# A change to a kernel

A Trainium2 kernel in Tile for eight cores. Each change is traced through the code before it is run; then its result is given, and at the end why.

## The inputs

From the reference program:

~~~python
kernel_name = 'mk_flamingo_gated_d1_seqx_r4_1e13eb'
~~~

The reference program's inputs, by name, type and shape, before any split over the cores:

~~~text
x: bfloat16 [2, 1024, 256]
ctx_1024: bfloat16 [2, 77, 256]
g_xattn: bfloat16 [1]
g_ffn: bfloat16 [1]
L0_xattn_Wq: bfloat16 [256, 512]
L0_xattn_Wk: bfloat16 [256, 512]
L0_xattn_Wv: bfloat16 [256, 512]
L0_xattn_Wo: bfloat16 [512, 256]
L0_xattn_bo: bfloat16 [256]
L0_ffn_w1: bfloat16 [1024, 256]
L0_ffn_b1: bfloat16 [1024]
L0_ffn_w2: bfloat16 [256, 1024]
L0_ffn_b2: bfloat16 [256]
~~~

## The kernel

This version passes the check below.

~~~python
from concourse import bass, mybir
from concourse.libnrt import PhysicalAddress, get_dma_mask_from_physical, logical_to_physical_core_id
BF = mybir.dt.bfloat16
F16 = mybir.dt.float16
F32 = mybir.dt.float32
ALU = mybir.AluOpType
ACT = mybir.ActivationFunctionType
AX = mybir.AxisListType
ENG = mybir.EngineType
GROUPS = [list(range(8))]
MAGIC = 12582912.0
EPS = 1e-5
N_ENG = 8
def input_shard_spec():
    return {
        "x": ("core_a", ("core_b", "hbm"), None),
        "ctx_1024": ("core_a", None, None),
        "L0_ffn_w1": (("core_a", "core_b", "hbm"), None),
        "L0_ffn_w2": (None, ("core_a", "core_b", "hbm")),
    }
def route_to_first(arm):
    rank = arm.logical % 8
    me = logical_to_physical_core_id(arm.logical % 128, arm.node_id_4 & 1, trn_type="TRN2")
    first = logical_to_physical_core_id((arm.logical - rank) % 128, arm.node_id_4 & 1, trn_type="TRN2")
    free = get_dma_mask_from_physical(me, first)
    engines = [e for e in range(16) if free >> e & 1][:N_ENG]
    assert len(engines) == N_ENG
    to = PhysicalAddress.from_phys(first)
    assert to.rid == arm.pa.rid
    return rank, to.pnc, arm.pa.rid, sum(1 << e for e in engines)
def kernel(tc, ins, outs):
    nc = tc.nc
    out = outs[0]
    x, ctx = ins["x"], ins["ctx_1024"]
    wq, wk, wv, wo = (ins["L0_xattn_" + n] for n in ("Wq", "Wk", "Wv", "Wo"))
    bo, w1, b1, w2, b2 = (ins[n] for n in ("L0_xattn_bo", "L0_ffn_w1", "L0_ffn_b1", "L0_ffn_w2", "L0_ffn_b2"))
    gx, gf = ins["g_xattn"], ins["g_ffn"]
    M, MP = 77, 80
    with (
        tc.tile_pool(name="sb", bufs=1) as sb,
        tc.tile_pool(name="ps", bufs=1, space=bass.MemoryType.PSUM) as ps,
    ):
        def T(shape, dt, name):
            return sb.tile(shape, dt, name=name)
        def B(bank, shape, dt, name):
            return ps.tile(shape, dt, name=name, tag=f"b{bank}")
        x_sb = T([128, 2, 256], BF, "x_sb")
        ctx_sb = T([MP, 256], BF, "ctx_sb")
        wq_sb, wk_sb, wv_sb = (T([128, 2, 512], BF, n) for n in ("wq_sb", "wk_sb", "wv_sb"))
        wo_sb = T([128, 4, 256], BF, "wo_sb")
        w1_sb = T([128, 256], BF, "w1_sb")
        w2_sb = T([128, 2, 128], BF, "w2_sb")
        g_sb = T([128, 2], BF, "g_sb")
        b1_sb = T([8, 128], BF, "b1_sb")
        bo_sb = T([1, 256], BF, "bo_sb")
        b2_sb = T([1, 256], BF, "b2_sb")
        nc.sync.dma_start(out=x_sb[:], in_=x[0].rearrange("(p t) d -> p t d", t=2))
        nc.scalar.dma_start(out=ctx_sb[0:M], in_=ctx[0])
        nc.sync.dma_start(out=wk_sb[:], in_=wk.rearrange("(k p) i -> p k i", p=128))
        nc.scalar.dma_start(out=ctx_sb[M:MP], in_=ctx[0, 0:MP - M])
        nc.sync.dma_start(out=wq_sb[:], in_=wq.rearrange("(k p) i -> p k i", p=128))
        nc.scalar.dma_start(out=w1_sb[:], in_=w1[:, :])
        nc.sync.dma_start(out=w2_sb[:], in_=w2.rearrange("(t p) h -> p t h", p=128))
        nc.scalar.preload_act_table_set("natural_log_exp_and_others")
        nc.sync.dma_start(out=wv_sb[:], in_=wv.rearrange("(k p) i -> p k i", p=128))
        nc.sync.dma_start(out=wo_sb[:], in_=wo.rearrange("(k p) d -> p k d", p=128))
        nc.sync.dma_start(out=b1_sb[:], in_=b1.rearrange("(r f) -> r f", r=8))
        nc.sync.dma_start(out=g_sb[:, 0:1], in_=gx[None, :].broadcast_to([128, 1]))
        nc.sync.dma_start(out=g_sb[:, 1:2], in_=gf[None, :].broadcast_to([128, 1]))
        nc.sync.dma_start(out=bo_sb[:], in_=bo[None, :])
        nc.sync.dma_start(out=b2_sb[:], in_=b2[None, :])
        ident = T([128, 128], BF, "ident")
        nc.gpsimd.memset(ident[:], 0.0)
        nc.gpsimd.affine_select(out=ident[:], in_=ident[:], pattern=[[-1, 128]], compare_op=ALU.not_equal, fill=1.0, base=0, channel_multiplier=1)
        onesb = T([128, 128], BF, "onesb")
        one16 = T([128, 1], F16, "one16")
        neg12 = T([128, 128], F16, "neg12")
        n8192 = T([128, 128], BF, "n8192")
        eps_t = T([128, 1], F32, "eps_t")
        eps2_t = T([128, 1], F32, "eps2_t")
        kb = T([128, 4, 5, 32], BF, "kb")
        vb = T([128, 4, 5, 32], BF, "vb")
        bog = T([128, 256], BF, "bog")
        b2c = T([128, 256], BF, "b2c")
        nc.vector.memset(onesb[:], 1.0)
        nc.vector.memset(eps_t[:], EPS)
        nc.vector.memset(eps2_t[:], EPS / 256.0)
        nc.vector.memset(kb[:], 0.0)
        nc.vector.memset(one16[:], 1.0)
        nc.vector.memset(neg12[:], -12.0)
        nc.vector.memset(vb[:], 0.0)
        nc.vector.memset(n8192[:], -8192.0)
        negi = T([128, 128], BF, "negi")
        nc.gpsimd.memset(negi[:], 0.0)
        nc.gpsimd.affine_select(out=negi[:], in_=negi[:], pattern=[[-1, 128]], compare_op=ALU.not_equal, fill=-1.0, base=0, channel_multiplier=1)
        ident16 = T([128, 128], F16, "ident16")
        nc.gpsimd.tensor_copy(ident16[:], ident[:])
        same = T([128, 8, 16], BF, "same")
        nc.gpsimd.affine_select(out=same[:], in_=onesb[:].rearrange("p (h j) -> p h j", h=8), pattern=[[-16, 8], [0, 16]], compare_op=ALU.is_ge, fill=0.0, base=0, channel_multiplier=1)
        nc.gpsimd.affine_select(out=same[:], in_=same[:], pattern=[[16, 8], [0, 16]], compare_op=ALU.is_ge, fill=0.0, base=15, channel_multiplier=-1)
        same4 = T([128, 8, 16], BF, "same4")
        nc.gpsimd.affine_select(out=same4[:], in_=same[:], pattern=[[16, 8], [0, 16]], compare_op=ALU.is_ge, fill=0.0, base=M - 65, channel_multiplier=-1)
        nc.gpsimd.memset(bog[:], 0.0)
        nc.gpsimd.memset(b2c[:], 0.0)
        wall = T([128, 8, 512], BF, "wall")
        yall = [T([128, 8, 256], BF, f"yall{t}") for t in range(2)]
        mine = T([128, 512], BF, "mine")
        y_sb = [T([128, 256], BF, f"y_sb{t}") for t in range(2)]
        xn = [T([128, 256], BF, f"xn{t}") for t in range(2)]
        xnT = [T([128, 2, 128], BF, f"xnT{t}") for t in range(2)]
        qT = [T([128, 4, 128], BF, f"qT{t}") for t in range(2)]
        ctxT = T([128, 2, MP], BF, "ctxT")
        vw = T([128, 5, 256], BF, "vw")
        w1T = wall[:, :, 0:256].rearrange("p r (k o) -> p r k o", k=2)
        w2T = wall[:, :, 256:512]
        st = T([128, 2, 6], F32, "st")
        mv = T([128, 2, 2], F32, "mv")
        rs1 = T([128, 2], F32, "rs1")
        mx = [T([128, 8], BF, f"mx{t}") for t in range(2)]
        mxb = [T([128, 128], BF, f"mxb{t}") for t in range(2)]
        e = [T([128, 5, 128], BF, f"e{t}") for t in range(2)]
        pT = [T([128, 5, 128], BF, f"pT{t}") for t in range(2)]
        rl = [T([128, 128], F32, f"rl{t}") for t in range(2)]
        rr = [T([128, 128], BF, f"rr{t}") for t in range(2)]
        x2c = [T([128, 256], F32, f"x2c{t}") for t in range(2)]
        xq = [T([128, 256], F16, f"xq{t}") for t in range(2)]
        xqT = [T([128, 2, 128], BF, f"xqT{t}") for t in range(2)]
        hr = [T([128, 512], BF, f"hr{t}") for t in range(2)]
        hq = [T([128, 8, 128], BF, f"hq{t}") for t in range(2)]
        mm = nc.tensor.matmul
        with (
            tc.collective(replica_groups=GROUPS, shared_outs=[wall[:], yall[0][:], yall[1][:]], sems=3) as cc,
            tc.manual_schedule(engines={ENG.PE, ENG.DVE, ENG.Activation}),
        ):
            def filler(bank, name):
                w = B(bank, [128, 512], F32, name)
                def fill(n, cols=128):
                    rhs = onesb[:].unsqueeze(1).broadcast_to([128, cols // 128, 128])
                    for _ in range(n):
                        mm(w[:, 0:cols], onesb[:], rhs, start=True, stop=True)
                return fill
            fill = filler(7, "warmA")
            fill(5, 512)
            nc.vector.bn_stats(st[:, 0, :], x_sb[:, 0, :])
            nc.vector.bn_aggr(mv[:, 0, :], st[:, 0, :])
            nc.vector.bn_stats(st[:, 1, :], x_sb[:, 1, :])
            nc.vector.bn_aggr(mv[:, 1, :], st[:, 1, :])
            ctxT_ps = B(1, [128, 2, MP], BF, "ctxT_ps")
            for k in range(2):
                nc.tensor.transpose(ctxT_ps[:, k, :], ctx_sb[:, k * 128:(k + 1) * 128], ident[0:MP, 0:MP])
            fill(8)
            nc.scalar.copy(ctxT[:], ctxT_ps[:])
            for t in range(2):
                nc.scalar.activation(rs1[:, t:t + 1], mv[:, t, 1:2], ACT.Ln, bias=eps_t[:])
                nc.scalar.activation(rs1[:, t:t + 1], rs1[:, t:t + 1], ACT.Exp, scale=-0.5)
                nc.vector.tensor_scalar(xn[t][:], x_sb[:, t, :], mv[:, t, 0:1], rs1[:, t:t + 1], ALU.subtract, ALU.mult)
            kT_ps = B(0, [128, 4, 5, 16], F32, "kT_ps")
            for m in range(4):
                for k in range(2):
                    mm(kT_ps[:, m], wk_sb[:, k, m * 128:(m + 1) * 128], ctxT[:, k, :], start=k == 0, stop=k == 1)
            xnT_ps = [None, None]
            for t in range(2):
                xnT_ps[t] = B(2 + t, [128, 2, 128], BF, f"xnT_ps{t}")
                for k in range(2):
                    nc.tensor.transpose(xnT_ps[t][:, k, :], xn[t][:, k * 128:(k + 1) * 128], ident[:])
                fill(4)
            nc.scalar.copy(xnT[0][:], xnT_ps[0][:])
            nc.vector.tensor_copy(xnT[1][:], xnT_ps[1][:])
            nc.scalar.copy(kb[64:128, :, :, 16:32], kT_ps[64:128])
            nc.vector.tensor_copy(kb[0:64, :, :, 0:16], kT_ps[0:64])
            for t in range(2):
                for half in range(2):
                    q_ps = B(4 + 2 * t + half, [128, 2, 128], F32, f"q_ps{t}{half}")
                    for i in range(2):
                        m = 2 * half + i
                        for k in range(2):
                            mm(q_ps[:, i, :], wq_sb[:, k, m * 128:(m + 1) * 128], xnT[t][:, k], start=k == 0, stop=k == 1)
                    if half == 0:
                        nc.scalar.mul(qT[t][:, 0:2, :], q_ps[:], 0.125)
                    else:
                        nc.vector.tensor_scalar(qT[t][:, 2:4, :], q_ps[:], 0.125, None, ALU.mult)
            fill = filler(7, "warmB")
            s_bank = ((1, 2), (3, 0))
            s_ps = [[None, None], [None, None]]
            sT_ps = [B(4, [128, 4, 128], F32, "sT_ps0"), B(6, [128, 4, 128], F32, "sT_ps1")]
            sT4_ps = B(5, [128, 2, 128], F32, "sT4_ps")
            def sT(t, c):
                return sT_ps[t][:, c, :] if c < 4 else sT4_ps[:, t, :]
            def scores(t):
                for half in range(2):
                    s_ps[t][half] = B(s_bank[t][half], [128, 2, 5, 2, 16], F32, f"s_ps{t}{half}")
                    for i in range(2):
                        mm(s_ps[t][half][:, i], qT[t][:, 2 * half + i, :], kb[:, 2 * half + i].rearrange("p c z -> p (c z)"), start=True, stop=True)
            def scores_T(t):
                for c in range(5):
                    for m in range(4):
                        mm(sT(t, c)[32 * m:32 * m + 32], kb[:, m, c, :], qT[t][:, m, :], start=c in (0, 4), stop=False)
            def maxima(t):
                for half in range(2):
                    nc.vector.tensor_reduce(
                        mx[t][:, 4 * half:4 * half + 4].rearrange("p (m s) -> p m s", m=2),
                        s_ps[t][half][:].rearrange("p m c s j -> p m s c j"), axis=AX.XY, op=ALU.max)
                nc.vector.tensor_copy(mxb[t][:].rearrange("p (h j) -> p h j", h=8), mx[t][:].unsqueeze(2).broadcast_to([128, 8, 16]))
            def less_max(t):
                for c in range(5):
                    mm(sT(t, c), mxb[t][:], negi[:], start=False, stop=c >= 3)
            def exps(t):
                nc.scalar.activation(e[t][:, 0:4, :], sT_ps[t][:], ACT.Exp)
                nc.scalar.activation(e[t][:, 4, :], sT4_ps[:, t, :], ACT.Exp)
            def sums(t, bank):
                sm_ps = B(bank, [128, 128], F32, f"sm_ps{t}")
                for c in range(5):
                    mm(sm_ps[:], (same if c < 4 else same4)[:].rearrange("p h j -> p (h j)"), e[t][:, c, :], start=c == 0, stop=c == 4)
                nc.scalar.activation(rl[t][:], sm_ps[:], ACT.Ln)
                nc.scalar.activation(rr[t][:], rl[t][:], ACT.Exp, scale=-1.0)
            def normalise(t):
                nc.vector.tensor_tensor(pT[t][:], e[t][:], rr[t][:].unsqueeze(1).broadcast_to([128, 5, 128]), ALU.mult)
            scores(0)
            scores_T(0)
            maxima(0)
            scores(1)
            wa = T([128, 512], BF, "wa")
            wr = T([128, 512], F16, "wr")
            nc.vector.tensor_scalar(wa[:, 0:256], w1_sb[:], 64.0, 127.0, ALU.mult, ALU.min)
            nc.vector.tensor_scalar(wa[:, 256:512], w2_sb[:].rearrange("p t h -> p (t h)"), 64.0, 127.0, ALU.mult, ALU.min)
            nc.vector.tensor_scalar(wr[:], wa[:], -128.0, 1536.0, ALU.max, ALU.add)
            fill(4)
            less_max(0)
            exps(0)
            scores_T(1)
            maxima(1)
            wT_ps = B(1, [128, 512], F32, "wT_ps")
            mm(wT_ps[:], neg12[:], one16[:].broadcast_to([128, 512]), start=True, stop=False)
            for k in range(4):
                mm(wT_ps[:, k * 128:(k + 1) * 128], wr[:, k * 128:(k + 1) * 128], ident16[:], start=False, stop=k == 3)
            b1_ps = B(2, [128, 8], F32, "b1_ps")
            mm(b1_ps[:], b1_sb[:], ident[0:8, 0:8], start=True, stop=True)
            sums(0, 3)
            nc.scalar.copy(mine[:], wT_ps[:])
            inc = cc.remote_dma_broadcast_einops(wall[:], mine[:], remote_sem=cc.sems[0], repeat="R p f -> S p R f")
            cc.wait_inc(cc.sems[0], inc, acquire=[wall[:]])
            less_max(1)
            exps(1)
            vT_ps = B(0, [128, 4, 5, 16], F32, "vT_ps")
            for m in range(4):
                for k in range(2):
                    mm(vT_ps[:, m], wv_sb[:, k, m * 128:(m + 1) * 128], ctxT[:, k, :], start=k == 0, stop=k == 1)
            nc.vector.tensor_copy(vb[0:64, :, 0:4, 0:16], vT_ps[0:64, :, 0:4])
            nc.vector.tensor_copy(vb[0:64, :, 4, 0:M - 64], vT_ps[0:64, :, 4, 0:M - 64])
            tg = T([128, 2], F32, "tg")
            nc.scalar.activation(tg[:], g_sb[:], ACT.Exp, scale=2.0)
            nc.vector.tensor_scalar(tg[:], tg[:], 1.0, None, ALU.add)
            nc.vector.reciprocal(tg[:], tg[:])
            nc.vector.tensor_scalar(tg[:], tg[:], -2.0, 1.0, ALU.mult, ALU.add)
            sf = T([128, 1], F32, "sf")
            nc.vector.tensor_scalar(bog[0:1, :], bo_sb[:], tg[0:1, 0:1], None, ALU.mult)
            nc.vector.tensor_scalar(sf[:], tg[:, 1:2], 1.0 / 65536.0, None, ALU.mult)
            normalise(0)
            nc.scalar.copy(vb[64:128, :, 0:4, 16:32], vT_ps[64:128, :, 0:4])
            nc.scalar.copy(vb[64:128, :, 4, 16:M - 48], vT_ps[64:128, :, 4, 0:M - 64])
            b1a = T([128, 8], F32, "b1a")
            b1c = T([128, 8], F16, "b1c")
            b2a = T([1, 256], BF, "b2a")
            b2r = T([1, 256], F16, "b2r")
            nc.vector.tensor_scalar(b1a[:], b1_ps[:], 64.0, 127.0, ALU.mult, ALU.min)
            nc.vector.tensor_scalar(b2a[:], b2_sb[:], 64.0, 127.0, ALU.mult, ALU.min)
            nc.vector.tensor_scalar(b1a[:], b1a[:], -128.0, MAGIC, ALU.max, ALU.add)
            nc.vector.tensor_scalar(b2r[:], b2a[:], -128.0, 1536.0, ALU.max, ALU.add)
            nc.vector.tensor_scalar(b1a[:], b1a[:], MAGIC, 16.0, ALU.subtract, ALU.mult)
            nc.vector.tensor_scalar(b2c[0:1, :], b2r[:], 1536.0, 1024.0, ALU.subtract, ALU.mult)
            nc.vector.tensor_scalar(b1c[:], b1a[:], 8192.0, None, ALU.add)
            vw_bank = (1, 2, 3)
            for g in range(3):
                cs = range(2 * g, min(2 * g + 2, 5))
                vw_ps = B(vw_bank[g], [128, 2, 256], F32, f"vw_ps{g}")
                for i, c in enumerate(cs):
                    for m in range(4):
                        mm(vw_ps[32 * m:32 * m + 32, i, :], vb[:, m, c, :], wo_sb[:, m, :], start=i == 0, stop=c == cs[-1])
                n = len(cs)
                nc.scalar.mul(vw[:, 2 * g:2 * g + n, :], vw_ps[:, 0:n, :], tg[:, 0:1])
                if g == 0:
                    sums(1, 0)
                    normalise(1)
            x2_ps = [B(4, [128, 256], F32, "x2_ps0"), B(6, [128, 256], F32, "x2_ps1")]
            st2 = [T([128, 6], F32, f"st2{t}") for t in range(2)]
            mv2 = [T([128, 2], F32, f"mv2{t}") for t in range(2)]
            rs2 = [T([128, 1], F32, f"rs2{t}") for t in range(2)]
            xc = [T([128, 256], F32, f"xc{t}") for t in range(2)]
            xqT_ps = [None, None]
            def x2(t):
                mm(x2_ps[t][:], ident[:], x_sb[:, t, :], start=True, stop=False)
                mm(x2_ps[t][:], onesb[:], bog[:], start=False, stop=False)
                for c in range(5):
                    mm(x2_ps[t][:], pT[t][:, c, :], vw[:, c, :], start=False, stop=c == 4)
            def ln2(t):
                nc.vector.bn_stats(st2[t][:], x2_ps[t][:])
                nc.vector.bn_aggr(mv2[t][:], st2[t][:])
                nc.scalar.activation(rs2[t][:], mv2[t][:, 1:2], ACT.Ln, bias=eps2_t[:], scale=1.0 / 256.0)
                nc.scalar.activation(rs2[t][:], rs2[t][:], ACT.Exp, scale=-0.5)
                nc.vector.tensor_scalar(xc[t][:], x2_ps[t][:], mv2[t][:, 0:1], None, ALU.subtract)
                nc.scalar.copy(x2c[t][:], x2_ps[t][:])
            def quant(t):
                nc.vector.tensor_scalar(xq[t][:], xc[t][:], rs2[t][:], 1536.0, ALU.mult, ALU.add)
            def xqT_mm(t):
                xqT_ps[t] = B(2 + t, [128, 2, 128], F32, f"xqT_ps{t}")
                mm(xqT_ps[t][:].rearrange("p k r -> p (k r)"), neg12[:], one16[:].broadcast_to([128, 256]), start=True, stop=False)
                for k in range(2):
                    mm(xqT_ps[t][:, k, :], xq[t][:, k * 128:(k + 1) * 128], ident16[:], start=False, stop=k == 1)
            def xqT_ev(t):
                nc.vector.tensor_scalar(xqT[t][:], xqT_ps[t][:], -128.0, 127.0, ALU.max, ALU.min)
            h_bank = ((0, 5), (1, 2))
            h_ps = [[None, None], [None, None]]
            def bias1(t):
                for b in range(2):
                    h_ps[t][b] = B(h_bank[t][b], [128, 4, 128], F32, f"h_ps{t}{b}")
                    mm(h_ps[t][b][:], ident16[:], b1c[:, 4 * b:4 * b + 4].unsqueeze(2).broadcast_to([128, 4, 128]), start=True, stop=False)
            def ffn1(t):
                for b in range(2):
                    for i in range(4):
                        for k in range(2):
                            mm(h_ps[t][b][:, i, :], w1T[:, 4 * b + i, k, :], xqT[t][:, k, :], start=False, stop=i == 3 and k == 1)
            def relu(t):
                nc.scalar.copy(hr[t][:], h_ps[t][0][:].rearrange("p r n -> p (r n)"))
                nc.vector.tensor_scalar(hq[t][:, 4:8, :], h_ps[t][1][:], 8192.0, 16320.0, ALU.max, ALU.min)
                nc.vector.tensor_scalar(hq[t][:, 0:4, :].rearrange("p r n -> p (r n)"), hr[t][:], 8192.0, 16320.0, ALU.max, ALU.min)
            y_ps = [None, None]
            def ffn2(t):
                y_ps[t] = B((4, 6)[t], [128, 256], F32, f"y_ps{t}")
                for i, r in enumerate((4, 5, 6, 7, 0, 1, 2, 3)):
                    mm(y_ps[t][:], hq[t][:, r, :], w2T[:, r, :], start=i == 0, stop=i == 7)
            def y_out(t):
                nc.vector.scalar_tensor_tensor(y_sb[t][:], y_ps[t][:], sf[:], x2c[t][:], ALU.mult, ALU.add)
            x2(0)
            ln2(0)
            bias1(0)
            quant(0)
            x2(1)
            cr_ps = B(1, [128, 256], F32, "cr_ps")
            mm(cr_ps[:], onesb[:], b2c[:], start=True, stop=False)
            for r in range(8):
                mm(cr_ps[:], n8192[:], w2T[:, r, :], start=False, stop=r == 7)
            crs = T([128, 256], F32, "crs")
            xqT_mm(0)
            xqT_ev(0)
            nc.scalar.mul(crs[:], cr_ps[:], sf[:])
            nc.gpsimd.tensor_tensor(x2c[0][:], x2c[0][:], crs[:], ALU.add)
            ln2(1)
            nc.gpsimd.tensor_tensor(x2c[1][:], x2c[1][:], crs[:], ALU.add)
            fill(4)
            ffn1(0)
            quant(1)
            xqT_mm(1)
            relu(0)
            xqT_ev(1)
            bias1(1)
            ffn1(1)
            ffn2(0)
            relu(1)
            y_out(0)
            ffn2(1)
            y_out(1)
            outv = out[:, :, :].rearrange("b n d -> (b n) d").rearrange("(r p t) d -> t p r d", r=8, t=2)
            for t in range(2):
                for arm in tc.SwitchCoreId([ENG.Pool, ENG.SP], n=512):
                    rank, pnc, rid, mask = route_to_first(arm)
                    if rank:
                        cc.remote_dma(yall[t][:, rank, :], y_sb[t][:], remote_sem=cc.sems[1 + t], pid=pnc, routing_id=rid, dma_engine_mask=mask)
                    else:
                        nc.sync.dma_start(out=outv[t, :, 0, :], in_=y_sb[t][:])
                        cc.wait_inc(cc.sems[1 + t], 7 * N_ENG, acquire=[yall[t][:]])
                        nc.sync.dma_start(out=outv[t, :, 1:8, :], in_=yall[t][:, 1:8, :])
~~~

## The check

Each version is built for the chip and then run in the instruction-level simulator with its race detector on. The run must end, and the outputs must be finite and agree with the reference within bounds. A version can fail by a data race, a semaphore race, a deadlock, NaN or inf, wrong values, a read of memory that it has not written, or a refusal by the build. The simulator fills memory that was never written with NaN and refuses most reads of bytes that still belong to an earlier tile. Tile gives a tile its slot at its first write; tiles of one tag take their slots in the order in which the code first writes them, while other ready work may be reordered; a deadlock over slots is found when the kernel is built.

## Change 1, to the kernel above

~~~diff
--- before.py
+++ after.py
@@ -45,7 +45,7 @@
         def B(bank, shape, dt, name):
             return ps.tile(shape, dt, name=name, tag=f"b{bank}")
         x_sb = T([128, 2, 256], BF, "x_sb")
-        ctx_sb = T([MP, 256], BF, "ctx_sb")
+        ctx_sb = T([M, 256], BF, "ctx_sb")
         wq_sb, wk_sb, wv_sb = (T([128, 2, 512], BF, n) for n in ("wq_sb", "wk_sb", "wv_sb"))
         wo_sb = T([128, 4, 256], BF, "wo_sb")
         w1_sb = T([128, 256], BF, "w1_sb")
@@ -55,18 +55,17 @@
         bo_sb = T([1, 256], BF, "bo_sb")
         b2_sb = T([1, 256], BF, "b2_sb")
         nc.sync.dma_start(out=x_sb[:], in_=x[0].rearrange("(p t) d -> p t d", t=2))
-        nc.scalar.dma_start(out=ctx_sb[0:M], in_=ctx[0])
+        nc.scalar.dma_start(out=ctx_sb[:], in_=ctx[0])
         nc.sync.dma_start(out=wk_sb[:], in_=wk.rearrange("(k p) i -> p k i", p=128))
-        nc.scalar.dma_start(out=ctx_sb[M:MP], in_=ctx[0, 0:MP - M])
+        nc.scalar.preload_act_table_set("natural_log_exp_and_others")
         nc.sync.dma_start(out=wq_sb[:], in_=wq.rearrange("(k p) i -> p k i", p=128))
-        nc.scalar.dma_start(out=w1_sb[:], in_=w1[:, :])
+        nc.sync.dma_start(out=w1_sb[:], in_=w1[:, :])
         nc.sync.dma_start(out=w2_sb[:], in_=w2.rearrange("(t p) h -> p t h", p=128))
-        nc.scalar.preload_act_table_set("natural_log_exp_and_others")
         nc.sync.dma_start(out=wv_sb[:], in_=wv.rearrange("(k p) i -> p k i", p=128))
         nc.sync.dma_start(out=wo_sb[:], in_=wo.rearrange("(k p) d -> p k d", p=128))
+        nc.scalar.dma_start(out=g_sb[:, 0:1], in_=gx[None, :].broadcast_to([128, 1]))
+        nc.scalar.dma_start(out=g_sb[:, 1:2], in_=gf[None, :].broadcast_to([128, 1]))
         nc.sync.dma_start(out=b1_sb[:], in_=b1.rearrange("(r f) -> r f", r=8))
-        nc.sync.dma_start(out=g_sb[:, 0:1], in_=gx[None, :].broadcast_to([128, 1]))
-        nc.sync.dma_start(out=g_sb[:, 1:2], in_=gf[None, :].broadcast_to([128, 1]))
         nc.sync.dma_start(out=bo_sb[:], in_=bo[None, :])
         nc.sync.dma_start(out=b2_sb[:], in_=b2[None, :])
         ident = T([128, 128], BF, "ident")
@@ -147,9 +146,10 @@
             nc.vector.bn_aggr(mv[:, 1, :], st[:, 1, :])
             ctxT_ps = B(1, [128, 2, MP], BF, "ctxT_ps")
             for k in range(2):
-                nc.tensor.transpose(ctxT_ps[:, k, :], ctx_sb[:, k * 128:(k + 1) * 128], ident[0:MP, 0:MP])
-            fill(8)
-            nc.scalar.copy(ctxT[:], ctxT_ps[:])
+                nc.tensor.transpose(ctxT_ps[:, k, 0:M], ctx_sb[:, k * 128:(k + 1) * 128], ident[0:M, 0:M])
+            fill(9)
+            nc.scalar.copy(ctxT[:, :, 0:M], ctxT_ps[:, :, 0:M])
+            nc.scalar.copy(ctxT[:, :, M:MP], ctxT_ps[:, :, 0:MP - M])
             for t in range(2):
                 nc.scalar.activation(rs1[:, t:t + 1], mv[:, t, 1:2], ACT.Ln, bias=eps_t[:])
                 nc.scalar.activation(rs1[:, t:t + 1], rs1[:, t:t + 1], ACT.Exp, scale=-0.5)
@@ -163,10 +163,10 @@
                 xnT_ps[t] = B(2 + t, [128, 2, 128], BF, f"xnT_ps{t}")
                 for k in range(2):
                     nc.tensor.transpose(xnT_ps[t][:, k, :], xn[t][:, k * 128:(k + 1) * 128], ident[:])
-                fill(4)
+                fill(3)
             nc.scalar.copy(xnT[0][:], xnT_ps[0][:])
+            nc.scalar.copy(kb[64:128, :, :, 16:32], kT_ps[64:128])
             nc.vector.tensor_copy(xnT[1][:], xnT_ps[1][:])
-            nc.scalar.copy(kb[64:128, :, :, 16:32], kT_ps[64:128])
             nc.vector.tensor_copy(kb[0:64, :, :, 0:16], kT_ps[0:64])
             for t in range(2):
                 for half in range(2):
@@ -179,7 +179,11 @@
                         nc.scalar.mul(qT[t][:, 0:2, :], q_ps[:], 0.125)
                     else:
                         nc.vector.tensor_scalar(qT[t][:, 2:4, :], q_ps[:], 0.125, None, ALU.mult)
-            fill = filler(7, "warmB")
+            wT_ps = B(7, [128, 512], F32, "wT_ps")
+            def fill(n, cols=128):
+                rhs = onesb[:].unsqueeze(1).broadcast_to([128, cols // 128, 128])
+                for _ in range(n):
+                    mm(wT_ps[:, 0:cols], onesb[:], rhs, start=True, stop=True)
             s_bank = ((1, 2), (3, 0))
             s_ps = [[None, None], [None, None]]
             sT_ps = [B(4, [128, 4, 128], F32, "sT_ps0"), B(6, [128, 4, 128], F32, "sT_ps1")]
@@ -202,11 +206,11 @@
                         s_ps[t][half][:].rearrange("p m c s j -> p m s c j"), axis=AX.XY, op=ALU.max)
                 nc.vector.tensor_copy(mxb[t][:].rearrange("p (h j) -> p h j", h=8), mx[t][:].unsqueeze(2).broadcast_to([128, 8, 16]))
             def less_max(t):
-                for c in range(5):
+                for c in (4, 0, 1, 2, 3):
                     mm(sT(t, c), mxb[t][:], negi[:], start=False, stop=c >= 3)
             def exps(t):
+                nc.scalar.activation(e[t][:, 4, :], sT4_ps[:, t, :], ACT.Exp)
                 nc.scalar.activation(e[t][:, 0:4, :], sT_ps[t][:], ACT.Exp)
-                nc.scalar.activation(e[t][:, 4, :], sT4_ps[:, t, :], ACT.Exp)
             def sums(t, bank):
                 sm_ps = B(bank, [128, 128], F32, f"sm_ps{t}")
                 for c in range(5):
@@ -215,86 +219,92 @@
                 nc.scalar.activation(rr[t][:], rl[t][:], ACT.Exp, scale=-1.0)
             def normalise(t):
                 nc.vector.tensor_tensor(pT[t][:], e[t][:], rr[t][:].unsqueeze(1).broadcast_to([128, 5, 128]), ALU.mult)
-            scores(0)
-            scores_T(0)
-            maxima(0)
-            scores(1)
             wa = T([128, 512], BF, "wa")
             wr = T([128, 512], F16, "wr")
             nc.vector.tensor_scalar(wa[:, 0:256], w1_sb[:], 64.0, 127.0, ALU.mult, ALU.min)
             nc.vector.tensor_scalar(wa[:, 256:512], w2_sb[:].rearrange("p t h -> p (t h)"), 64.0, 127.0, ALU.mult, ALU.min)
             nc.vector.tensor_scalar(wr[:], wa[:], -128.0, 1536.0, ALU.max, ALU.add)
             fill(4)
+            scores(0)
+            scores_T(0)
+            maxima(0)
+            scores(1)
+            mm(wT_ps[:], neg12[:], one16[:].broadcast_to([128, 512]), start=True, stop=False)
+            for k in range(4):
+                mm(wT_ps[:, k * 128:(k + 1) * 128], wr[:, k * 128:(k + 1) * 128], ident16[:], start=False, stop=k == 3)
+            nc.scalar.copy(mine[:], wT_ps[:])
+            inc = cc.remote_dma_broadcast_einops(wall[:], mine[:], remote_sem=cc.sems[0], repeat="R p f -> S p R f")
+            cc.wait_inc(cc.sems[0], inc, acquire=[wall[:]])
+            tg = T([128, 2], F32, "tg")
+            sf = T([128, 1], F32, "sf")
+            nc.scalar.activation(tg[:], g_sb[:], ACT.Exp, scale=2.0)
             less_max(0)
             exps(0)
             scores_T(1)
             maxima(1)
-            wT_ps = B(1, [128, 512], F32, "wT_ps")
-            mm(wT_ps[:], neg12[:], one16[:].broadcast_to([128, 512]), start=True, stop=False)
-            for k in range(4):
-                mm(wT_ps[:, k * 128:(k + 1) * 128], wr[:, k * 128:(k + 1) * 128], ident16[:], start=False, stop=k == 3)
-            b1_ps = B(2, [128, 8], F32, "b1_ps")
+            b1_ps = B(1, [128, 8], F32, "b1_ps")
             mm(b1_ps[:], b1_sb[:], ident[0:8, 0:8], start=True, stop=True)
-            sums(0, 3)
-            nc.scalar.copy(mine[:], wT_ps[:])
-            inc = cc.remote_dma_broadcast_einops(wall[:], mine[:], remote_sem=cc.sems[0], repeat="R p f -> S p R f")
-            cc.wait_inc(cc.sems[0], inc, acquire=[wall[:]])
-            less_max(1)
-            exps(1)
-            vT_ps = B(0, [128, 4, 5, 16], F32, "vT_ps")
+            vT_ps = B(7, [128, 4, 5, 16], F32, "vT_ps")
             for m in range(4):
                 for k in range(2):
                     mm(vT_ps[:, m], wv_sb[:, k, m * 128:(m + 1) * 128], ctxT[:, k, :], start=k == 0, stop=k == 1)
+            vw_ps = [B(1 + g, [128, 2, 256], F32, f"vw_ps{g}") for g in range(3)]
+            def fill(n, cols=512):
+                rhs = onesb[:].unsqueeze(1).broadcast_to([128, cols // 128, 128])
+                for _ in range(n):
+                    mm(vw_ps[2][:].rearrange("p a b -> p (a b)")[:, 0:cols], onesb[:], rhs, start=True, stop=True)
+            less_max(1)
+            sums(0, 0)
+            exps(1)
+            nc.vector.tensor_scalar(tg[:], tg[:], 1.0, None, ALU.add)
             nc.vector.tensor_copy(vb[0:64, :, 0:4, 0:16], vT_ps[0:64, :, 0:4])
+            nc.vector.reciprocal(tg[:], tg[:])
             nc.vector.tensor_copy(vb[0:64, :, 4, 0:M - 64], vT_ps[0:64, :, 4, 0:M - 64])
-            tg = T([128, 2], F32, "tg")
-            nc.scalar.activation(tg[:], g_sb[:], ACT.Exp, scale=2.0)
-            nc.vector.tensor_scalar(tg[:], tg[:], 1.0, None, ALU.add)
-            nc.vector.reciprocal(tg[:], tg[:])
             nc.vector.tensor_scalar(tg[:], tg[:], -2.0, 1.0, ALU.mult, ALU.add)
-            sf = T([128, 1], F32, "sf")
-            nc.vector.tensor_scalar(bog[0:1, :], bo_sb[:], tg[0:1, 0:1], None, ALU.mult)
-            nc.vector.tensor_scalar(sf[:], tg[:, 1:2], 1.0 / 65536.0, None, ALU.mult)
-            normalise(0)
             nc.scalar.copy(vb[64:128, :, 0:4, 16:32], vT_ps[64:128, :, 0:4])
             nc.scalar.copy(vb[64:128, :, 4, 16:M - 48], vT_ps[64:128, :, 4, 0:M - 64])
+            normalise(0)
             b1a = T([128, 8], F32, "b1a")
             b1c = T([128, 8], F16, "b1c")
             b2a = T([1, 256], BF, "b2a")
             b2r = T([1, 256], F16, "b2r")
+            nc.vector.tensor_scalar(bog[0:1, :], bo_sb[:], tg[0:1, 0:1], None, ALU.mult)
             nc.vector.tensor_scalar(b1a[:], b1_ps[:], 64.0, 127.0, ALU.mult, ALU.min)
             nc.vector.tensor_scalar(b2a[:], b2_sb[:], 64.0, 127.0, ALU.mult, ALU.min)
             nc.vector.tensor_scalar(b1a[:], b1a[:], -128.0, MAGIC, ALU.max, ALU.add)
             nc.vector.tensor_scalar(b2r[:], b2a[:], -128.0, 1536.0, ALU.max, ALU.add)
             nc.vector.tensor_scalar(b1a[:], b1a[:], MAGIC, 16.0, ALU.subtract, ALU.mult)
+            def vw_group(g):
+                cs = range(2 * g, min(2 * g + 2, 5))
+                for i, c in enumerate(cs):
+                    for m in range(4):
+                        mm(vw_ps[g][32 * m:32 * m + 32, i, :], vb[:, m, c, :], wo_sb[:, m, :], start=i == 0, stop=c == cs[-1])
+                n = len(cs)
+                nc.scalar.mul(vw[:, 2 * g:2 * g + n, :], vw_ps[g][:, 0:n, :], tg[:, 0:1])
+            fill(3)
+            sums(1, 5)
+            normalise(1)
             nc.vector.tensor_scalar(b2c[0:1, :], b2r[:], 1536.0, 1024.0, ALU.subtract, ALU.mult)
             nc.vector.tensor_scalar(b1c[:], b1a[:], 8192.0, None, ALU.add)
-            vw_bank = (1, 2, 3)
+            nc.vector.tensor_scalar(sf[:], tg[:, 1:2], 1.0 / 65536.0, None, ALU.mult)
             for g in range(3):
-                cs = range(2 * g, min(2 * g + 2, 5))
-                vw_ps = B(vw_bank[g], [128, 2, 256], F32, f"vw_ps{g}")
-                for i, c in enumerate(cs):
-                    for m in range(4):
-                        mm(vw_ps[32 * m:32 * m + 32, i, :], vb[:, m, c, :], wo_sb[:, m, :], start=i == 0, stop=c == cs[-1])
-                n = len(cs)
-                nc.scalar.mul(vw[:, 2 * g:2 * g + n, :], vw_ps[:, 0:n, :], tg[:, 0:1])
-                if g == 0:
-                    sums(1, 0)
-                    normalise(1)
+                vw_group(g)
             x2_ps = [B(4, [128, 256], F32, "x2_ps0"), B(6, [128, 256], F32, "x2_ps1")]
             st2 = [T([128, 6], F32, f"st2{t}") for t in range(2)]
             mv2 = [T([128, 2], F32, f"mv2{t}") for t in range(2)]
             rs2 = [T([128, 1], F32, f"rs2{t}") for t in range(2)]
             xc = [T([128, 256], F32, f"xc{t}") for t in range(2)]
             xqT_ps = [None, None]
-            def x2(t):
+            def x2_base(t):
                 mm(x2_ps[t][:], ident[:], x_sb[:, t, :], start=True, stop=False)
                 mm(x2_ps[t][:], onesb[:], bog[:], start=False, stop=False)
+            def x2(t):
                 for c in range(5):
                     mm(x2_ps[t][:], pT[t][:, c, :], vw[:, c, :], start=False, stop=c == 4)
             def ln2(t):
-                nc.vector.bn_stats(st2[t][:], x2_ps[t][:])
-                nc.vector.bn_aggr(mv2[t][:], st2[t][:])
+                if t == 0:
+                    nc.vector.bn_stats(st2[t][:], x2_ps[t][:])
+                    nc.vector.bn_aggr(mv2[t][:], st2[t][:])
                 nc.scalar.activation(rs2[t][:], mv2[t][:, 1:2], ACT.Ln, bias=eps2_t[:], scale=1.0 / 256.0)
                 nc.scalar.activation(rs2[t][:], rs2[t][:], ACT.Exp, scale=-0.5)
                 nc.vector.tensor_scalar(xc[t][:], x2_ps[t][:], mv2[t][:, 0:1], None, ALU.subtract)
@@ -308,7 +318,7 @@
                     mm(xqT_ps[t][:, k, :], xq[t][:, k * 128:(k + 1) * 128], ident16[:], start=False, stop=k == 1)
             def xqT_ev(t):
                 nc.vector.tensor_scalar(xqT[t][:], xqT_ps[t][:], -128.0, 127.0, ALU.max, ALU.min)
-            h_bank = ((0, 5), (1, 2))
+            h_bank = ((0, 5), (1, 7))
             h_ps = [[None, None], [None, None]]
             def bias1(t):
                 for b in range(2):
@@ -330,33 +340,36 @@
                     mm(y_ps[t][:], hq[t][:, r, :], w2T[:, r, :], start=i == 0, stop=i == 7)
             def y_out(t):
                 nc.vector.scalar_tensor_tensor(y_sb[t][:], y_ps[t][:], sf[:], x2c[t][:], ALU.mult, ALU.add)
+            x2_base(0)
+            x2_base(1)
             x2(0)
             ln2(0)
+            x2(1)
             bias1(0)
-            quant(0)
-            x2(1)
-            cr_ps = B(1, [128, 256], F32, "cr_ps")
+            cr_ps = B(7, [128, 256], F32, "cr_ps")
             mm(cr_ps[:], onesb[:], b2c[:], start=True, stop=False)
             for r in range(8):
                 mm(cr_ps[:], n8192[:], w2T[:, r, :], start=False, stop=r == 7)
             crs = T([128, 256], F32, "crs")
             xqT_mm(0)
+            quant(0)
+            nc.vector.bn_stats(st2[1][:], x2_ps[1][:])
+            nc.vector.bn_aggr(mv2[1][:], st2[1][:])
             xqT_ev(0)
+            ln2(1)
             nc.scalar.mul(crs[:], cr_ps[:], sf[:])
             nc.gpsimd.tensor_tensor(x2c[0][:], x2c[0][:], crs[:], ALU.add)
-            ln2(1)
             nc.gpsimd.tensor_tensor(x2c[1][:], x2c[1][:], crs[:], ALU.add)
-            fill(4)
             ffn1(0)
             quant(1)
             xqT_mm(1)
-            relu(0)
             xqT_ev(1)
             bias1(1)
+            relu(0)
             ffn1(1)
             ffn2(0)
+            y_out(0)
             relu(1)
-            y_out(0)
             ffn2(1)
             y_out(1)
             outv = out[:, :, :].rearrange("b n d -> (b n) d").rearrange("(r p t) d -> t p r d", r=8, t=2)
~~~

### Trace

1. Hunks in order.
 - Loads: `ctx_sb` shrinks to `[M, 256]` and its second load goes. The table preload moves earlier, `w1_sb` goes to the sync queue, and the `g_sb` loads go to scalar.
 - Context transpose: it writes 77 columns, and a second `nc.scalar.copy` fills columns 77 to 79 of `ctxT`. Filler counts change.
 - The `kb` high-half copy moves one line up.
 - `wT_ps` moves to tag b7 and doubles as the filler target.
 - `less_max` runs c = 4 first, and `exps` does chunk 4 first.
 - The weight rounding, transpose and broadcast move earlier. `b1_ps` goes to b1, `vT_ps` to b7, `vw_ps` is declared in advance on b1 to b3, and a third `fill` writes `vw_ps[2]`. `sums` uses banks 0 and 5.
 - `x2` is split into `x2_base` and `x2`, and `ln2` loses its statistics for t = 1.
 - `h_bank` for t = 1 becomes (1, 7).
 - The tail is reordered: `cr_ps` goes to b7; `quant(0)`, the t = 1 statistics, `ln2(1)`, `relu(0)` and `y_out(0)` all move.

2. Context padding. Who writes `ctxT[:, :, 77:80]`? `nc.scalar.copy(ctxT[:, :, M:MP], ctxT_ps[:, :, 0:MP - M])` does, from columns 0 to 2, which the transposes wrote. These are the same duplicate rows that the removed DMA supplied. Each transpose has an odd count of 77. The Trainium skill's PSUM page says the half-word after the last element is zeroed; that is column 77 of the same 80-wide block, and no line reads it. Block 1 starts at byte 160, a multiple of 4. `ident[0:M, 0:M]` matches 77 partitions. Closed by the two copies.

3. Loads and tables. `g_sb` is written in both columns before the `Exp` that reads it. `w1_sb` keeps its name and full coverage. No problem there.

4. Tag b7. The first-write order is `warmA`, `q_ps11` (4 + 2 + 1 = 7), `wT_ps`, `vT_ps`, `cr_ps`, `h_ps11`.
 - The last `warmA` filler precedes the q matmuls.
 - `q_ps11` is drained into `qT[1]` before `fill(4)` writes `wT_ps`.
 - `wT_ps` is read into `mine` before `vT_ps`.
 - `vT_ps` is read by the four `vb` copies before `cr_ps`.
 - `cr_ps` is read by `nc.scalar.mul(crs...)`, which comes before `bias1(1)`.
 The filler leaves 128.0 in `wT_ps[:, 0:128]`, but the `neg12` matmul over 512 columns has `start=True` and overwrites it. No cycle appears.

5. Tags b0 to b3.
 - b0: `kT_ps`, `s_ps11`, `sm_ps0`, `h_ps00`. `maxima(1)` reads `s_ps11` before `sums(0, 0)`.
 - b1: `ctxT_ps`, `s_ps00`, `b1_ps`, `vw_ps0`, `h_ps10`. The `b1a` operation reads `b1_ps` before `vw_group(0)`.
 - b2: `xnT_ps0`, `s_ps01`, `vw_ps1`, `xqT_ps0`.
 - b3: `xnT_ps1`, `s_ps10`, `vw_ps2`, `xqT_ps1`. The third `fill` writes `vw_ps2` after `maxima(1)`, and `vw_group(2)` restarts it with `start=True` in all four quadrants.
 Declaring `vw_ps` early does not take a slot, because the slot comes at first write.

6. Tags b4 to b6. b5 holds `q_ps01`, `sT4_ps`, `sm_ps1`, `h_ps01`. `exps(1)` is the last reader of `sT4_ps`, and it precedes `sums(1, 5)`. b4 and b6 hold `sT_ps`, then `x2_ps`, then `y_ps`. `x2_base(1)` on b6 comes after `exps(1)`. In order.

7. Accumulation bits with c = 4 first. For t = 1, does `start=c in (0, 4)` on `sT4_ps[:, 1]` destroy t = 0? It clears bits in bank 5, not data, and `less_max(0)` is already earlier in the PE order. For t = 1 the bits of columns 128 to 255 are then set before `less_max(1)` adds. The `stop` flag has no hardware effect. Closed by `less_max(0)` standing before `scores_T(1)`.

8. `vw` and gate values. `tg` runs Exp, add, reciprocal, then multiply-add before `vw_group`, and `bog` is written before `x2_base`. `sf` is written before `crs` and `y_out`. `b1c` is written before `bias1(0)`. `normalise(0)` follows `sums(0, 0)`, and `normalise(1)` follows `sums(1, 5)`. All writers precede their readers.

9. Split of `x2`. `x2_base(0)` starts bank 4 and `x2_base(1)` starts bank 6; the five products accumulate afterwards with `start=False`. The interleaving is across different banks. `ln2(0)` reads after `x2(0)`. For t = 1, `bn_stats(st2[1], x2_ps[1])` and `bn_aggr` stand after `x2(1)` and before `ln2(1)`. Correct.

10. First quantised transpose. The new lines are, in order:
 `xqT_mm(0)`
 `quant(0)`
 `nc.vector.bn_stats(st2[1][:], x2_ps[1][:])`.
 `xqT_mm(0)` issues `mm(xqT_ps[0][:, k, :], xq[0][:, k * 128:(k + 1) * 128], ident16[:], ...)` for k = 0 and 1, reading columns 0 to 127 and 128 to 255 of `xq[0]`. Who has written `xq[0]` by then? The only writer is `quant(0)`: `nc.vector.tensor_scalar(xq[t][:], xc[t][:], rs2[t][:], 1536.0, ALU.mult, ALU.add)`. In the old order `quant(0)` stood before `x2(1)`, ahead of `xqT_mm(0)`; that call was removed and now comes one line after the reader.

11. Could a dependency still hold the PE behind the vector write? Dependencies follow the order in which the code traces accesses. At the matmul `xq[0]` has no earlier writer, so no read-after-write edge exists. The later `quant(0)` becomes a write after that read, which orders it behind the matmul, so waiting cannot help. `xq0` has its own name, hence its own tag in a `bufs=1` pool, and no earlier tile of that tag lends it bytes. The tile does not even have a slot from a write when the read is traced. The matmul therefore reads never-written memory on every schedule.

12. The t = 1 pair for contrast: `quant(1)` stands before `xqT_mm(1)`, and `xqT_ev(1)` follows. `ln2(1)` comes earlier still and fills `xc[1]` and `rs2[1]`. That half is sound.

13. Remaining tail. `relu(0)` reads `h_ps[0]` after `ffn1(0)`, and `bias1(1)` takes b1 and b7 after `vw_ps0` and `cr_ps` are consumed. `y_out(0)` reads `x2c[0]` after the gpsimd add, whose operands are all in SBUF. The `cc.sems` use is unaltered, with `inc` and 7 * 8 as before.

14. Weighing. Only step 10 is a fault, and it is certain on every schedule. The forecast is a read of `xq[0]` before its first write. Its other possible appearances are NaN through `xqT_ps[0]` if the read is let through, or a complaint at build about a tile that is read without a slot. The unwritten read is the first thing met.

Verdict before the run: it reads memory that it has not written, or goes out of bounds (chance of passing: 3 in 100).

### Result

The version read memory that it had not written, or went out of bounds.

~~~text
concourse.bass_interp.WorkerFailure: Worker process crashed during simulation: 1 (exit code 1), 2 (exit code 1), 3 (exit code 1), 4 (exit code 1), 5 (exit code 1), 6 (exit code 1), 7 (exit code 1), 8 (exit code 1)
Worker 1 raised RuntimeError: Attempt to read data for sbuf tensor xq0_194 (id: 64) accessed memory that's uninitialized
(The other workers' errors are in this exception's `raised`, and on stderr.)
~~~

## Trying a fix

Step 10 of the trace found this fault: the message's `xq0_194` is `xq[0]`, read by the matmuls of `xqT_mm(0)` one line before `quant(0)`, its only writer; workers 1 to 8 all fail alike. The repair has to put `quant(0)` ahead of `xqT_mm(0)`; the t = 1 pair is already in that order.

~~~diff
--- before.py
+++ after.py
@@ -352,6 +352,6 @@
                 mm(cr_ps[:], n8192[:], w2T[:, r, :], start=False, stop=r == 7)
             crs = T([128, 256], F32, "crs")
+            quant(0)
             xqT_mm(0)
-            quant(0)
             nc.vector.bn_stats(st2[1][:], x2_ps[1][:])
             nc.vector.bn_aggr(mv2[1][:], st2[1][:])
~~~

With `quant(0)` first, the matmuls on `xq[0]` gain a true dependency on the vector write, whose inputs `xc[0]` and `rs2[0]` come from `ln2(0)`. The two calls run on different engines, so the swap leaves each engine's own order as it was, and `quant(0)` needs nothing that `xqT_mm(0)` writes, so the swap adds no cyclic wait. The remaining risk is a second fault hidden behind the crash, in the bank reuse of b7 or in the zero-region starts of the regrouped matmuls; the traced orders of both look sound. Chance of passing: 88 in 100.

The patched version passed the check.

The run confirms that the patched version passes the whole check; it was not run on a chip. The message of the failed run prints only worker 1's error and gives an exit code of 1 for each of the eight, so that all fail alike is inferred from their running the same code. The swap cures the fault: the matmuls on `xq[0]` now wait for the vector write. It keeps the rest of change 1, and the statistics of t = 1 still follow `quant(0)` on the vector engine. Any place for `quant(0)` between `ln2(0)` and `xqT_mm(0)` would supply the same write.

## Why change 1 failed

Tile derives dependencies from the traced order of accesses. A read that is traced before any write of its tile gets no read-after-write edge, and the later write only becomes a write after a read. The rule comes from the code's order together with the message, which refuses a read of unwritten memory.

In the first kernel `quant(0)` stood before `x2(1)`, ahead of `xqT_mm(0)`, and that order protected these lines.

A chip would be harmed too, though not run: the matmul would multiply whatever bytes SBUF held, and `xqT[0]`, then the outputs of t = 0, would be built from them.

The trace in hindsight. The forecast was right. Step 10 decided it, and step 11 showed why no dependency could help.

Step 7 is true, and it could have added one check: with `stop=c >= 3`, c = 4 closes `sT4_ps` and c = 3 closes `sT_ps`, so each group still ends on its last matmul in the new order.

Step 6 is incomplete where it says that b4 and b6 "hold `sT_ps`, then `x2_ps`, then `y_ps`": `q_ps00` and `q_ps10` are the first tiles of those tags. Both are read into `qT` before `scores_T` writes `sT_ps`, so its conclusion holds.

The result settles step 14's doubt: the build went through, and the uninitialized read was met in simulation. The patched version passed, so no second fault was hidden behind the first.

To carry over. When helper calls are reordered in a Tile kernel, check for every tile that the call writing it still comes before the call reading it; a write traced after the read gives no edge that could make the read wait.
